# A change to a kernel

A Trainium2 kernel in raw Bass. Each change is traced through the code before it is run; then its result is given, and at the end why.

## The inputs

From the reference program:

~~~python
kernel_name = 'mk_conv_seq_d2_conv_nchw96_r4_490bd8'
~~~

The reference program's inputs, by name, type and shape:

~~~text
x: float32 [4, 24, 64, 64]
L0_conv_rpb_table: float32 [225, 3]
L0_conv_qkv_w: float32 [72, 24]
L0_conv_qkv_b: float32 [72]
L0_conv_proj_w: float32 [24, 24]
L0_conv_proj_b: float32 [24]
L0_conv_norm1_g: float32 [24]
L0_conv_norm1_b: float32 [24]
L0_conv_norm2_g: float32 [24]
L0_conv_norm2_b: float32 [24]
L0_conv_pin_w: float32 [126, 24]
L0_conv_dw_w: float32 [126, 1, 3, 3]
L0_conv_pout_w: float32 [24, 63]
L1_conv_w1: float32 [24, 24]
L1_conv_b1: float32 [24]
L1_conv_g1: float32 [24]
L1_conv_be1: float32 [24]
L1_conv_m1: float32 [24]
L1_conv_v1: float32 [24]
L1_conv_wg: float32 [48, 48]
L1_conv_bg: float32 [48]
L1_conv_gg: float32 [48]
L1_conv_beg: float32 [48]
L1_conv_mg: float32 [48]
L1_conv_vg: float32 [48]
L1_conv_w2: float32 [24, 48]
L1_conv_b2: float32 [24]
L1_conv_g2: float32 [24]
L1_conv_be2: float32 [24]
L1_conv_m2: float32 [24]
L1_conv_v2: float32 [24]
L1_conv_wf1: float32 [96, 24]
L1_conv_bf1: float32 [96]
L1_conv_wf2: float32 [24, 96]
L1_conv_bf2: float32 [24]
~~~

## The kernel

This version passes the check below. Parts that the changes do not touch are left out, as marked.

~~~python
from contextlib import ExitStack
import concourse.bass as bass
from concourse import mybir
F32 = mybir.dt.float32
F32R = mybir.dt.float32r
ALU = mybir.AluOpType
ACT = mybir.ActivationFunctionType
AX = mybir.AxisListType
B, C, H, W = 4, 24, 64, 64
NT = H * W
WS, SHIFT = 8, 4
NH, HD = 3, 8
HID = 63
BC = B * C
# ... lines 15 to 20 stand in the diff
KX = BC + 1 + NREG
TOK = CH // 128
GR = TOK * 4
SPLIT = C // 2
STACKS = ((0, SPLIT), (SPLIT, C))
RS = 9 * SPLIT
MASKED = -100.0
LN_EPS, BN_EPS = 1e-5, 1e-5
PACK = {
    "eye": (128, 128), "wq": (KX, 128), "wk": (KX, 128), "wv": (KX, BC), "scales": (128, 4),
    "vecs": (BC, 14), "vecs_g": (128, 5), "vecs_x": (128, 12),
# ... lines 32 to 40 stand in the diff
    PACK_AT[_name] = _at
    _at += _c
PACK_W = _at
PACK_LOADS = (0, PACK_AT["rpb"], PACK_AT["wproj"], PACK_W)
(V_N1G, V_N1B, V_B1, V_G1, V_BE1, V_M1, V_V1, V_B2, V_G2, V_BE2, V_M2, V_V2, V_BF2, V_BNEPS) = range(14)
# ... lines 46 to 51 stand in the diff
def build(nc, xw, xt, feat, pack, out):
    scratch = nc.dram_tensor("scratch", [B, PAD + C * NT + PAD], F32, kind="Internal").ap()
    with ExitStack() as ctx:
        def sb(stack, name, shape, dt=F32):
            return stack.enter_context(nc.sbuf_tensor(name, shape, dt))
        def sem(name):
            return ctx.enter_context(nc.semaphore(name))
        psum = ctx.enter_context(nc.psum_tensor("psum", [128, 8 * 512], F32))
        def bank(n, cols=512):
            return psum[:, 512 * n:512 * n + cols]
# ... lines 62 to 76 left out
        x1s = sb(ctx, "x1s", [BC, 2, 8, W])
        xin = sb(ctx, "xin", [BC, RING, CH])
        ot = sb(ctx, "ot", [128, 2, TOK * BC])
        mt = sb(ctx, "mt", [BC + 1, CH])
        rz = sb(ctx, "rz", [128, 2, 12, 2])
        mx = sb(ctx, "mx", [128, 2, 4 * NH])
        def wt(name, c0=0, c1=None):
            r, c = PACK[name]
            a = PACK_AT[name]
            return pk[0:r, a + c0:a + (c if c1 is None else c1)]
        def vec(n):
            return wt("vecs", n, n + 1)
        def vec_x(n):
            return wt("vecs_x", n, n + 1)
        wca, wcb = wt("pina"), wt("pinb")
        until_x2 = ExitStack()
        x1 = sb(until_x2, "x1", [128, H, W])
# ... lines 94 to 97 left out
        att.enter_context(nc.sbuf_tensor("under", [128, (40960 - 22528) // 4], F32))
# ... lines 99 to 112 left out
        x2 = sb(late, "x2", [128, NT])
# ... lines 114 to 116 left out
        wmin = sb(late, "wmin", [128, H, 2])
        x3 = sb(late, "x3", [128, 2, CH])
        yo = sb(late, "yo", [128, 2, CH])
        late.enter_context(nc.sbuf_tensor("rest", [128, (32768 - 27648) // 4], F32))
        whole = ExitStack()
        gated = sb(whole, "gated", [128, 2, NT])
        whole.close()
        near = sb(late, "near", [128, NRING, 8, W])
        gg = sb(late, "gg", [128, 2, 2, CH])
# ... lines 126 to 128 left out
        gf = sb(hidden, "gf", [F4, 2, B, CH])
# ... lines 130 to 133 left out
        stacked = [sta[:, 1, :], stb[:, 1, :]]
        x_in = [sem(f"x_in{n}") for n in range(RING)]
        channels_in = [sem(f"channels_in{n}") for n in range(RING)]
        rows_in, first_in, rpb_in, weights_in = (sem(n) for n in ("rows_in", "first_in", "rpb_in", "weights_in"))
        values_zeroed, value_ones, filled, biased_ready, zeros_ready = (
            sem(n) for n in ("values_zeroed", "value_ones", "filled", "biased_ready", "zeros_ready"))
        roots_ready, folding, folded = sem("roots_ready"), sem("folding"), sem("folded")
        shift_made, shift_ready = sem("shift_made"), sem("shift_ready")
        sum_ready, mean_ready, cen_ready, sqr_ready, ssq_ready, var_ready, rstd_ready, xhat_ready, xs_turned, \
            xs_ready = (sem(n) for n in ("sum_ready", "mean_ready", "cen_ready", "sqr_ready", "ssq_ready", "var_ready",
                                         "rstd_ready", "xhat_ready", "xs_turned", "xs_ready"))
        x1_turned, sum2_ready, cen2_ready, sqr2_ready, ssq2_ready, var2_ready, rstd2_ready = (
            sem(n) for n in ("x1_turned", "sum2_ready", "cen2_ready", "sqr2_ready", "ssq2_ready", "var2_ready",
                             "rstd2_ready"))
        logs_ready, logs2_ready = sem("logs_ready"), sem("logs2_ready")
        gained_ready, norm2_ready, y_ready = sem("gained_ready"), sem("norm2_ready"), sem("y_ready")
        y_stored = [sem(f"y_stored{par}") for par in range(2)]
        x1_stored = [sem(f"x1_stored{par}") for par in range(2)]
        q_made, k_made, stq_ready, kmv_ready = (sem(n) for n in ("q_made", "k_made", "stq_ready", "kmv_ready"))
        v_made, val_ready = sem("v_made"), sem("val_ready")
        scores_made, max_ready, diff_ready, turned, probs_ready, mixed = (
            sem(n) for n in ("scores_made", "max_ready", "diff_ready", "turned", "probs_ready", "mixed"))
        rz_ready, ot_ready, out_turned, mt_ready, projected, x1s_ready = (
            sem(n) for n in ("rz_ready", "ot_ready", "out_turned", "mt_ready", "projected", "x1s_ready"))
        bordered, edged = ([sem(f"{name}{n}") for n in range(2)] for name in ("bordered", "edged"))
        pads_in, stack_in = sem("pads_in"), [[[sem(f"stack_in{n}{b}{h}") for h in range(2)] for b in range(B)]
                                      for n in range(2)]
        conv_made, gelu_ready, gated_ready = sem("conv_made"), sem("gelu_ready"), sem("gated_ready")
# ... lines 162 to 168 stand in the diff
        near_in = [sem(f"near_in{n}") for n in range(NRING)]
        near_in_pool, last_stored = sem("near_in_pool"), sem("last_stored")
        stored = [sem(f"stored{par}") for par in range(2)]
        S1, T1, S2, T2, SG, TG, BF = 0, 1, 2, 3, 4, 5, 6
        R1, RG, R2, L1, LG, L2 = 9, 10, 11, 12, 13, 14
        def col(n, rows=BC):
            return small[0:rows, n:n + 1]
        def wait(eng, s, count):
            if isinstance(count, int) and count <= 0:
                return
# ... lines 179 to 188 stand in the diff
            return 16 * (1 if par else 3) * (b + 1)
        def x1_count(par, b):
            return 16 * (4 if par else 5) * (b + 1)
        def store_y(queue, m):
            b, i = divmod(m, 2)
            queue.wait_ge(y_ready, m + 1)
            tokens = scratch[b, PAD:PAD + C * NT].rearrange("(t c) -> t c", c=C)
            def rows_of(row, groups):
                part = tokens[W * row:W * (row + 8 * groups)]
                return part.rearrange("(g p k) c -> p g (k c)", g=groups, k=TOK)
            def half_of(row):
                return tokens[W * row:W * (row + 4)].rearrange("(p k) c -> p (k c)", k=TOK)
            done = y_stored[i]
            if i:
                queue.dma_start(rows_of(32 - SHIFT, 4), ytok[:, 1]).then_inc(done, 16)
            else:
                queue.dma_start(rows_of(8 - SHIFT, 3), ytok[:, 0, 1:4]).then_inc(done, 16)
                queue.dma_start(half_of(H - SHIFT), ytok[0:64, 0, 0]).then_inc(done, 16)
                queue.dma_start(half_of(0), ytok[64:128, 0, 0]).then_inc(done, 16)
        def load_stack(queue, b, h, paced=False):
            half = NT // 2
            for n in range(2):
                c0, c1 = STACKS[n]
                for y in range(3):
                    if paced and (n or y):
                        at, before = divmod(3 * n + y - 1, 3)
                        queue.wait_ge(stack_in[at][b][h], 16 * (before + 1))
                    src = scratch[b]
                    off = PAD + (y - 1) * W - 1 + c0 * NT + half * h
                    src = bass.AP(src.tensor, src.offset + off, [[NT, c1 - c0], [1, 3], [half // 2, 2], [1, half // 2]])
                    dst = stack(n, b)[y:RS:3, half * h:half * h + half].rearrange("p (q n) -> p q n", q=2)
                    queue.dma_start(dst, src).then_inc(stack_in[n][b][h], 16)
        def near_count(c):
            return 64 * ((c + 3) // NRING) - (32 if c % NRING == 1 else 0)
        def place_near(queue, c, images, done):
            queue.wait_ge(h_doubled, NCH)
            queue.wait_ge(near_ready, 2 * (c + 1))
            lanes = near[:, c % NRING].rearrange("p r w -> p (r w)")
            for b in images:
                at = 32 * (LANE[b] ^ 1)
                queue.dma_start(chunk(stacked[b // 2], c)[at:at + C], lanes[32 * LANE[b]:32 * LANE[b] + C])\
                    .then_inc(done, 16)
        out_rows = out.rearrange("b c h w -> (b c) (h w)")
        def store_result(queue, c, images, done):
            queue.wait_ge(yo_ready, c + 1)
# ... lines 234 to 239 stand in the diff
            p0, p1, p2, p3 = PACK_LOADS
            def load_tokens(m):
                if m >= RING:
                    sp.wait_ge(cen_ready, m - RING + 1)
                sp.dma_start(xtok[:, m % RING], xt[:, GR * C * m:GR * C * (m + 1)]).then_inc(x_in[m % RING], 16)
            def load_channels(m):
                if m >= RING:
                    sp.wait_ge(x1s_ready, m - RING + 1)
                sp.dma_start(xin[:, m % RING], chunk(xw, m)).then_inc(channels_in[m % RING], 16)
            def store_x1(m):
                b, i = divmod(m, 2)
# ... lines 251 to 257 stand in the diff
                        sp.dma_start(dst[:, H - SHIFT:H], src[:, 0:SHIFT]).then_inc(x1_stored[i], 16)
                        sp.dma_start(dst[:, 0:8 - SHIFT], src[:, SHIFT:8]).then_inc(x1_stored[i], 16)
                    else:
                        sp.dma_start(dst[:, r0:r0 + 8], src).then_inc(x1_stored[i], 16)
            def wait_for_y(b):
                for par in range(2):
                    sp.wait_ge(y_stored[par], y_count(par, b))
            load_tokens(0)
            sp.dma_start(pk[:, p0:p1], pack[:, p0:p1]).then_inc(first_in, 16)
            sp.dma_start(xs[BC:KX, :, :], feat.rearrange("k (i n) -> k i n", i=2)).then_inc(rows_in, 16)
            load_tokens(1)
            sp.dma_start(pk[:, p1:p2], pack[:, p1:p2]).then_inc(rpb_in, 16)
            load_tokens(2)
            sp.dma_start(pk[:, p2:p3], pack[:, p2:p3]).then_inc(weights_in, 16)
# ... lines 272 to 274 left out
            sp.dma_start(bass.AP(scratch.tensor, 0, [[2 * PAD + C * NT, B], [PAD + C * NT, 2], [1, PAD]]),
                         feat[1:2, 0:2 * B * PAD].rearrange("o (b e n) -> (o b) e n", b=B, e=2))\
                .then_inc(pads_in, 16)
            for m in range(NCH):
                if m + RING < NCH:
                    load_tokens(m + RING)
                if m >= 3:
                    store_y(sp, m - 3)
# ... lines 283 to 286 left out
                if m in (4, 6):
                    if m == 4:
                        sp.wait_ge(pads_in, 16)
                    b = m // 2 - 2
                    wait_for_y(b)
                    load_stack(sp, b, 0, False)
                if m in (5, 7):
                    load_stack(sp, m // 2 - 2, 1, False)
            store_y(sp, 5)
            wait_for_y(2)
            sp.wait_ge(scores_made, 4 * NCH)
            load_stack(sp, 2, 0)
            store_x1(6)
            store_y(sp, 6)
            store_y(sp, 7)
            load_stack(sp, 2, 1)
            store_x1(7)
            wait_for_y(3)
            sp.wait_ge(conv_made, NCH // 2)
            load_stack(sp, 3, 0)
            sp.wait_ge(conv_made, NCH)
            load_stack(sp, 3, 1)
# ... lines 309 to 316 stand in the diff
        def _(pool):
            g = nc.gpsimd
            g.memset(val[:], 0.0).then_inc(values_zeroed, 1)
            pool.wait_ge(values_zeroed, 1)
            blocks = val.rearrange("k a t p j h c -> k (a t p j h) c")
# ... lines 322 to 327 left out
            g.memset(x1[:, :, :], 0.0).then_inc(x1_zeroed, 1)
            def centre(m):
                pool.wait_ge(sum_ready, m + 1)
                g.tensor_scalar(mean[:, :], sums[:, 0, :], 1.0 / C, None, ALU.mult).then_inc(mean_ready, 1)
# ... lines 332 to 334 left out
            def first_norm(m):
                pool.wait_ge(rstd_ready, m + 1)
                pool.wait_ge(xs_turned, m)
                g.tensor_tensor(xhat[:, :, :].rearrange("p k (r c) -> p (k r) c", c=C), cen[:, m % 2],
                                rstd[:, 0, :].unsqueeze(2).to_broadcast([128, GR, C]), ALU.mult).then_inc(xhat_ready, 1)
            def gain(m):
                par = m % 2
                pool.wait_ge(cen2_ready, m + 1)
                wait(pool, norm2_ready, m)
                g.tensor_tensor(gained[:, :, :], cen2[:, par],
                                wt("gain2").unsqueeze(1).to_broadcast([128, GR, C]), ALU.mult)\
                    .then_inc(gained_ready, 1)
            def second_norm(m):
                b, par = divmod(m, 2)
# ... lines 349 to 354 left out
                g.tensor_tensor(cen2[:, par], gained[:, :, :],
                                rstd[:, 1, :].unsqueeze(2).to_broadcast([128, GR, C]), ALU.mult).then_inc(norm2_ready, 1)
                pool.wait_ge(norm2_ready, m + 1)
                if b:
                    pool.wait_ge(y_stored[par], y_count(par, b - 1))
# ... lines 360 to 363 left out
            def edges(b, h):
                rows = slice(H // 2 * h, H // 2 * h + H // 2)
                for n in range(2):
# ... lines 367 to 373 left out
                    mask(image[:, rows, W - 1:W], 1).then_inc(edged[n], 1)
            def subtract_max(t):
                pool.wait_ge(max_ready, t + 1)
                wait(pool, turned, t - 1)
# ... lines 378 to 408 left out
            edges(1, 0)
            gain(7)
            second_norm(7)
            edges(1, 1)
            for b in (2, 3):
# ... lines 414 to 421 stand in the diff
            def make_q(m):
                pe.wait_ge(xs_ready, m + 1)
                if m < 2:
                    pe.wait_ge(rows_in, 16)
                mm(bank(6), wt("wq"), xs[:, m % 2, :], start=True, stop=True).then_inc(q_made, 1)
            def make_k(m):
                wait(pe, x1s_ready, m - 2)
                mm(bank(7), wt("wk"), xs[:, m % 2, :], start=True, stop=True).then_inc(k_made, 1)
            def make_v(m, at=6):
                if m:
                    pe.wait_ge(stq_ready, m + 1)
                for t in range(TOK):
                    for c in range(4):
                        l = mm(bank(at)[32 * c:32 * c + 32, BC * t:BC * t + BC],
                               xs[:, m % 2, 128 * t + 32 * c:128 * t + 32 * c + 32], wt("wv"), start=True, stop=True)
                l.then_inc(v_made, 1)
            def turn_xhat(m, at=6):
                pe.wait_ge(xhat_ready, m + 1)
                for k in range(TOK):
                    l = nc.tensor.transpose(bank(at)[0:BC, 128 * k:128 * k + 128], xhat[:, k, :], wt("eye"))
                l.then_inc(xs_turned, 1)
            def turn_x1(m):
                pe.wait_ge(x1s_ready, m + 1)
                rows = x1s[:, m % 2].rearrange("b r w -> b (r w)").rearrange("b (p k) -> b k p", k=TOK)
                for k in range(TOK):
                    l = nc.tensor.transpose(bank(6)[:, BC * k:BC * k + BC], rows[:, k, :],
                                            wt("eye", 0, BC)[0:BC])
                l.then_inc(x1_turned, 1)
            def scores(t):
                m, pair = divmod(t, 4)
                if pair == 0:
                    pe.wait_ge(stq_ready, m + 1)
                    pe.wait_ge(kmv_ready, NH * (m + 1))
                wait(pe, biased_ready, t)
                for w in range(2):
                    n = 2 * pair + w
                    for b in range(B):
                        p, j = divmod(b, 2)
                        rows = slice(32 * b, 32 * b + 32)
# ... lines 461 to 464 left out
            def turn(t):
                pe.wait_ge(diff_ready, t + 1)
                wait(pe, probs_ready, t)
                for k in range(2 * NH):
                    for j in range(2):
                        rows = slice(64 * j, 64 * j + 64)
# ... lines 471 to 474 left out
            def mix(m, l):
                t, half = 4 * m + l, l // 2
                if l == 0:
                    pe.wait_ge(val_ready, m + 1)
                if l % 2 == 0:
                    wait(pe, ot_ready, 2 * m + half - 1)
                pe.wait_ge(probs_ready, t + 1)
                o = bank(4 + half)
                for k in range(2 * NH):
                    p, h = divmod(k, NH)
                    at = VW * (6 * (l % 2) + k)
# ... lines 486 to 497 left out
            def project(m):
                pe.wait_ge(mt_ready, m + 1)
                mm(bank(7)[0:BC], wt("wproj"), mt[:, :], start=True, stop=True).then_inc(projected, 1)
            def convolve(u):
# ... lines 502 to 505 left out
                wait(pe, gated_ready, u - 3)
                mm(bank(u % 4), wca, chunk(stack(0, b), c), start=True, stop=False)
                mm(bank(u % 4), wcb, chunk(stack(1, b), c), start=False, stop=True).then_inc(conv_made, 1)
# ... lines 509 to 547 left out
            for n in range(4):
                mm(bank(7, 2 * NH * WT), pt[:, 0, 0, 0:128], pt[:, 0, 0, :], start=True, stop=True)
# ... lines 550 to 558 left out
            turn(0)
            scores(2)
            pe.wait_ge(weights_in, 16)
            pe.wait_ge(filled, 1)
            for m in range(NCH):
# ... lines 564 to 578 stand in the diff
            project(7)
            convolve(3)
            pe.wait_ge(cen2_ready, NCH - 1)
            turn_x1(7)
            for u in range(4, B * NCH):
                convolve(u)
                c = u - (B - 1) * NCH
# ... lines 586 to 594 left out
            def grapher_in_first():
                for p in range(2):
                    mm(bank(p), wt("wgh", 128 * p, 128 * p + 128), chunk(stacked[0], 0), start=True, stop=False)
                pe.wait_ge(near_ready, 2)
                for p in range(2):
                    mm(bank(p), wt("wgx", 128 * p, 128 * p + 128), near[:, 0].rearrange("p r w -> p (r w)"),
                       start=False, stop=True).then_inc(wg_made, 1)
            def grapher_in(c):
                pe.wait_ge(near_in[c % NRING], near_count(c))
                if c == 1:
                    pe.wait_ge(near_in_pool, 32)
                wait(pe, gg_ready, 2 * c)
                for p in range(2):
                    for g in range(2):
                        rows, cols = slice(64 * g, 64 * g + 64), slice(64 * (g ^ p), 64 * (g ^ p) + 64)
                        l = mm(bank(p)[cols], wt("wg", 64 * p, 64 * p + 64)[rows], chunk(stacked[p], c)[rows],
                               start=True, stop=True)
# ... lines 612 to 648 stand in the diff
            a = nc.scalar.activation
            def square(k, m):
                centred, consumed, done = ((cen_ready, ssq_ready, sqr_ready), (cen2_ready, ssq2_ready, sqr2_ready))[k]
                act.wait_ge(centred, m + 1)
                wait(act, consumed, m)
                a(sqr[:, k], (cen2 if k else cen)[:, m % 2], ACT.Square).then_inc(done, 1)
            def take_xs(m, at=6):
                act.wait_ge(xs_turned, m + 1)
                wait(act, v_made, m - 1)
                a(xs[0:BC, m % 2, :], bank(at)[0:BC], ACT.Identity, bias=vec(V_N1B), scale=vec(V_N1G))\
                    .then_inc(xs_ready, 1)
            def take_q(m):
                act.wait_ge(q_made, m + 1)
                wait(act, scores_made, 4 * (m - 1))
                a(stq[:, m % 2, :], bank(6), ACT.Copy, scale=wt("scales", 3, 4)).then_inc(stq_ready, 1)
            def take_k(m, heads):
                act.wait_ge(k_made, m + 1)
                wait(act, scores_made, 4 * (m - 1))
                for h in heads:
                    dst, src, own = keys_of(h, m % 2)
                    a(dst, src, ACT.Copy, scale=own).then_inc(kmv_ready, 1)
            def take_v(m, at=6):
                act.wait_ge(v_made, m + 1)
                wait(act, mixed, 4 * (m - 1))
                if m < 2:
                    act.wait_ge(value_ones, 1)
                for w in range(2):
                    rows = slice(64 * w, 64 * w + 64)
                    dst = val[rows, m % 2].rearrange("k t p j h c -> k (t p j h) c")[:, :, HD * w:HD * w + HD]
                    l = a(dst, bank(at)[rows, 0:TOK * BC].rearrange("k (x d) -> k x d", d=HD), ACT.Copy)
                l.then_inc(val_ready, 1)
            def take_out(m):
                act.wait_ge(out_turned, m + 1)
                wait(act, projected, m)
                if m == 0:
                    act.wait_ge(filled, 1)
                a(mt[0:BC, :], bank(7)[0:BC], ACT.Copy).then_inc(mt_ready, 1)
            def exps(t):
                act.wait_ge(turned, t + 1)
                wait(act, mixed, t - 1)
# ... lines 689 to 720 left out
            def root(k, m):
                summed, logged, used, done = ((ssq_ready, logs_ready, xhat_ready, rstd_ready),
                                              (ssq2_ready, logs2_ready, norm2_ready, rstd2_ready))[k]
                act.wait_ge(summed, m + 1)
                a(logs[:, k, :], squares[:, k, :], ACT.Ln, bias=vec_x(X_BNEPS), scale=1.0 / C).then_inc(logged, 1)
                act.wait_ge(logged, m + 1)
                wait(act, used, m)
                a(rstd[:, k, :], logs[:, k, :], ACT.Exp, scale=-0.5).then_inc(done, 1)
# ... lines 729 to 735 left out
            a(col(L1, 128), vec_x(X_V1), ACT.Ln, bias=vec_x(X_BNEPS))
            a(col(L2, 128), vec_x(X_V2), ACT.Ln, bias=vec_x(X_BNEPS))
            a(col(LG, 128), wt("vecs_g", 4, 5), ACT.Ln, bias=vec_x(X_BNEPS)).then_inc(roots_ready, 1)
# ... lines 739 to 744 left out
            a(col(R1, 128), col(L1, 128), ACT.Exp, scale=-0.5)
            a(col(R2, 128), col(L2, 128), ACT.Exp, scale=-0.5)
            a(col(RG, 128), col(LG, 128), ACT.Exp, scale=-0.5).then_inc(roots_ready, 1)
            exps(0)
            for m in range(NCH):
                attend(m)
# ... lines 751 to 757 stand in the diff
                a(gel[:, u % 4, :], bank(u % 4)[0:64], ACT.Gelu).then_inc(gelu_ready, 1)
            act.wait_ge(folded, 1)
            square(1, 6)
            gelu_c(0)
            take_out(7)
            gelu_c(1)
            for u in range(2, B * NCH):
# ... lines 765 to 767 left out
                c = u - (B - 1) * NCH
# ... lines 769 to 771 left out
            normed(NCH - 1)
            def gelu_g(c):
                wait(act, w2_made, c - 1)
                for p in range(2):
                    act.wait_ge(wg_made, 2 * c + p + 1)
# ... lines 777 to 786 stand in the diff
            act.wait_ge(shift_ready, 1)
            for c in range(NCH):
                if c + 1 < NCH:
                    gelu_g(c + 1)
                gelu_f(c)
        @block.vector
        def _(dve):
            v = nc.vector
            def add_up(k, m):
                if k == 0:
                    dve.wait_ge(x_in[m % RING], 16 * (m // RING + 1))
                    wait(dve, cen_ready, min(m, 2))
                    wait(dve, mean_ready, m - 2)
                    src, done = xtok[:, m % RING].rearrange("p (g c) -> p g c", c=C), sum_ready
                else:
                    dve.wait_ge(x1_turned, m + 1)
                    wait(dve, cen2_ready, m)
                    src, done = bank(6)[:, 0:TOK * BC].rearrange("p (g c) -> p g c", c=C), sum2_ready
                v.tensor_reduce(sums[:, k, :], src, AX.X, ALU.add).then_inc(done, 1)
                return src
            def centre(k, m):
                src = add_up(k, m)
                summed, done, dst = ((sum_ready, cen_ready, cen), (sum2_ready, cen2_ready, cen2))[k]
                if k:
                    wait(dve, y_ready, m - 1)
                dve.wait_ge(summed, m + 1)
                v.scalar_tensor_tensor(dst[:, m % 2], sums[:, k, :].unsqueeze(2).to_broadcast([128, GR, C]), -1.0 / C,
                                       src, ALU.mult, ALU.add).then_inc(done, 1)
            def variance(k, m):
                squared_, summed, logged = ((sqr_ready, ssq_ready, logs_ready), (sqr2_ready, ssq2_ready, logs2_ready))[k]
                dve.wait_ge(squared_, m + 1)
                wait(dve, logged, min(m, NCH - 2))
                if k and m == NCH - 1:
                    dve.wait_ge(var2_ready, 1)
                v.tensor_reduce(squares[:, k, :], sqr[:, k], AX.X, ALU.add).then_inc(summed, 1)
                if k and m >= NCH - 2:
                    dve.wait_ge(summed, m + 1)
                    wait(dve, rstd2_ready, m)
                    v.tensor_scalar(var[:, k, :], squares[:, k, :], 1.0 / C, LN_EPS, ALU.mult, ALU.add)\
                        .then_inc(var2_ready, 1)
            def normalise(m):
                dve.wait_ge(rstd_ready, m + 1)
                wait(dve, xs_turned, m)
# ... lines 830 to 832 left out
            def row_max(t):
                slot = t % 2
                dve.wait_ge(scores_made, t + 1)
                wait(dve, diff_ready, t - 1)
# ... lines 837 to 843 left out
            def divide(m, half):
# ... lines 845 to 847 left out
                v.reciprocal(rz[:, half], o[:, :, 2 * HD:VW]).then_inc(rz_ready, 1)
                dve.wait_ge(rz_ready, g + 1)
                wait(dve, out_turned, m - 1)
                v.tensor_tensor(ot[:, m % 2, 2 * BC * half:2 * BC * (half + 1)]
                                .rearrange("p (n w d) -> p n w d", w=2, d=HD),
                                o[:, :, 0:2 * HD].rearrange("p n (w d) -> p n w d", d=HD),
                                rz[:, half].unsqueeze(3).to_broadcast([128, 12, 2, HD]), ALU.mult).then_inc(ot_ready, 1)
            def residual(m):
                b, par = divmod(m, 2)
                dve.wait_ge(projected, m + 1)
                dve.wait_ge(channels_in[m % RING], 16 * (m // RING + 1))
                if b:
                    dve.wait_ge(x1_stored[par], x1_count(par, b - 1))
                    dve.wait_ge(x1_turned, m - 1)
                src = bank(7)[0:BC].rearrange("p (w r s) -> p w r s", r=WS, s=WS)
                add = xin[:, m % RING].rearrange("p (w r s) -> p w r s", r=WS, s=WS)
                dst = x1s[:, par]
# ... lines 865 to 880 left out
            def fold_grapher():
# ... lines 882 to 884 left out
                v.tensor_tensor(wt("wgh"), wt("wgh"), wt("wgx"), ALU.add).then_inc(signed, 1)
                for n in range(2):
                    v.scalar_tensor_tensor(wt("wg", 64 * n, 64 * n + 64), wt("wg_near", 64 * n, 64 * n + 64),
                                           wt("sign", n, n + 1), wt("wg", 64 * n, 64 * n + 64), ALU.mult, ALU.add)
            def fold_taps():
# ... lines 890 to 892 left out
                v.tensor_tensor(wcb, wcb, wt("dwb"), ALU.mult).then_inc(folded, 1)
# ... lines 894 to 934 left out
            for h in range(NH):
                dst, src, own = keys_of(h, 0)
                v.tensor_scalar(dst, src, own, None, ALU.mult).then_inc(kmv_ready, 1)
# ... lines 938 to 944 left out
                attend(m)
            def gate(u):
                b, c = divmod(u, NCH)
                dve.wait_ge(gelu_ready, u + 1)
                v.tensor_tensor(gated[64 * (b % 2):64 * (b % 2) + 64, b // 2, c * CH:(c + 1) * CH],
# ... lines 950 to 968 stand in the diff
                    dve.wait_ge(near_in[c % NRING], near_count(c - NRING))
                    if c == NRING + 1:
                        dve.wait_ge(near_in_pool, 32)
                for q in range(2):
                    wm = wmin[:, 8 * c:8 * c + 8, :].rearrange("p (r q) x -> p q r x", q=2)[:, q]
                    v.tensor_tensor(near[:, c % NRING].rearrange("p (r q) (w x) -> p q r w x", q=2, x=2)[:, q],
                                    hmin[:, q, :].rearrange("p (w x) -> p w x", x=2).unsqueeze(1)
                                    .to_broadcast([128, 4, W // 2, 2]),
                                    wm.unsqueeze(2).to_broadcast([128, 4, W // 2, 2]), ALU.min)\
                        .then_inc(near_ready, 1)
            def second_residual(n):
                dve.wait_ge(pout_made, n + 1)
# ... lines 981 to 988 stand in the diff
            variance(1, 6)
            gate(0)
            residual(7)
            gate(1)
            gate(2)
# ... lines 994 to 996 left out
            for u in range(4, B * NCH):
                gate(u)
                c = u - (B - 1) * NCH
# ... lines 1000 to 1003 left out
            second_residual(NCH - 1)
            for n in range(NCH - 3, NCH):
                column_minima(n)
            dve.wait_ge(pout_made, NCH)
            v.tensor_tensor(hmin[:, :, :], hacc[:, 0:2], hacc[:, 2:4], ALU.min).then_inc(hmin_ready, 1)
# ... lines 1009 to 1015 stand in the diff
            def add_shortcut(c):
# ... lines 1017 to 1032 stand in the diff
    return nc
def lay_out(a):
    import numpy as np
    f = np.float32
    def stack_rows():
        return [(slice(3 * z + y, RS, 9), y, z) for y in range(3) for z in range(3)]
    x = np.roll(a["x"], (WS - SHIFT, -SHIFT), axis=(2, 3))
    x = x.reshape(B, C, 2, 2, 2, WS, 4, 2, WS).transpose(0, 2, 3, 4, 6, 7, 1, 5, 8)
# ... lines 1041 to 1045 left out
    region = np.broadcast_to(2 * below + beyond, (2, 4, 2, WS, WS)).reshape(2 * CH)
    feat = np.zeros((1 + NREG, 2 * CH), f)
# ... lines 1048 to 1052 left out
    for b in range(B):
        rows = slice(C * b, C * b + C)
        p["wq"][rows, 32 * b:32 * b + C] = qkv_w[0:C].T
        p["wk"][rows, 32 * b:32 * b + C] = qkv_w[C:2 * C].T
        p["wv"][rows, rows] = qkv_w[2 * C:].T
        p["wq"][BC, 32 * b:32 * b + C] = qkv_b[0:C]
        p["wk"][BC, 32 * b:32 * b + C] = qkv_b[C:2 * C]
        p["wv"][BC, rows] = qkv_b[2 * C:]
        pair, j = divmod(b, 2)
        p["wk"][BC, 32 * b + C:32 * b + C + NREG] = MASKED
        for r in range(NREG):
            at = 2 * (r // 2 if pair == 0 else 0) + (r % 2 if j == 1 else 0)
            p["wq"][BC + 1 + r, 32 * b + C + at] = 1.0
            p["wk"][BC + 1 + r, 32 * b + C + at] = -MASKED
            p["scales"][32 * b + C + r, :] = 1.0
        for i in range(NH):
            p["scales"][32 * b + HD * i:32 * b + HD * i + HD, i] = 1.0
        p["scales"][32 * b:32 * b + C, 3] = HD ** -0.5
        for h in range(NH):
            at = 2 * HD * (NH * pair + h) + HD * j
# ... lines 1073 to 1079 stand in the diff
        wg_h, wg_x = a["L1_conv_wg"][:, 0:C].T, a["L1_conv_wg"][:, C:].T
        p["wgh"][lane:lane + C, at:at + G2], p["wgx"][lane:lane + C, at:at + G2] = wg_h, wg_x
        p["wg"][lane:lane + C, 64 * pair:64 * pair + G2] = wg_h
# ... lines 1083 to 1091 stand in the diff
                p["vecs_x"][wide, n] = a["L1_conv_" + name]
    p["vecs_x"][:, X_BNEPS] = BN_EPS
    y, z = np.divmod(np.arange(WT), WS)
    at = (y[:, None] - y[None, :] + WS - 1) * (2 * WS - 1) + z[:, None] - z[None, :] + WS - 1
    p["rpb"][:] = np.tile(a["L0_conv_rpb_table"][at].transpose(0, 2, 1)[:, :, None], (2, 1, 2, 1)).reshape(128, 2 * NH * WT)
# ... lines 1097 to 1100 left out
    for n, name in enumerate(per_channel):
        p["vecs"][:, n] = np.tile(a[name], B)
    p["gain2"][:], p["shift2"][:] = a["L0_conv_norm2_g"], a["L0_conv_norm2_b"]
    p["vecs"][:, V_BNEPS] = BN_EPS
    for n, name in enumerate(["bg", "gg", "beg", "mg", "vg"]):
        for at in (0, 64):
            p["vecs_g"][at:at + G2, n] = a["L1_conv_" + name]
    p["bf1"][:, 0] = a["L1_conv_bf1"]
    pin, taps = a["L0_conv_pin_w"], a["L0_conv_dw_w"].reshape(2 * HID, 9)
    for part in range(2):
        outs, src = slice(64 * part, 64 * part + HID), slice(HID * part, HID * part + HID)
        for n, (weights, taps_of) in enumerate((("pina", "dwa"), ("pinb", "dwb"))):
            for rows, y, z in stack_rows():
                p[weights][rows, outs] = pin[src, slice(*STACKS[n])].T
                p[taps_of][rows, outs] = taps[None, src, 3 * y + z]
    p["wf2"][:, 0:C] = a["L1_conv_wf2"].T
    for rows, y, z in stack_rows():
        p["edge"][rows] = (z != 0, z != 2, y != 0, y != 2)
# ... lines 1119 to 1122 left out
def kernel(**inputs):
# ... lines 1124 to 1129 left out
    out = nc.dram_tensor("out", (B, C, H, W), F32, kind="ExternalOutput").ap()
    build(nc, *args, out)
    return run_bass_kernel_spmd(nc, [arrays], core_ids=[0]).results[0]["out"]
~~~

## The check

Each version is built for the chip and then run in the instruction-level simulator with its race detector on. The run must end, and the outputs must be finite and agree with the reference within bounds. A version can fail by a data race, a semaphore race, a deadlock, NaN or inf, wrong values, a read of memory that it has not written, or a refusal by the build. The simulator fills memory that was never written with NaN and refuses most reads of bytes that still belong to an earlier tile.

## Change 1, to the kernel above

~~~diff
--- before.py
+++ after.py
@@ -15,6 +15,7 @@
 G2 = 2 * C
 F4 = 4 * C
 CH = 512
+HALF = CH // 2
 NCH = NT // CH
 WT = WS * WS
 NREG = 4
@@ -32,9 +33,9 @@
     "rpb": (128, 2 * NH * WT),
     "wproj": (BC + 1, BC), "gain2": (128, C), "shift2": (128, C), "edge": (RS, 4),
     "bf1": (F4, 1), "pina": (RS, 128), "pinb": (RS, 128), "dwa": (RS, 128), "dwb": (RS, 128),
-    "pout": (128, 128), "w1": (128, 128), "wg_near": (128, 2 * 64), "wg": (128, 2 * 64), "sign": (128, 2),
+    "pout": (128, 32), "w1": (128, 32), "wg_near": (128, 2 * 64), "wg": (128, 2 * 64), "sign": (128, 2),
     "wgh": (128, 256), "wgx": (128, 256),
-    "w2": (128, 128), "wf1": (128, F4), "wf2": (F4, 32),
+    "w2": (128, 32), "wf1": (128, F4), "wf2": (F4, 32),
 }
 PACK_AT, _at = {}, 0
 for _name, (_r, _c) in PACK.items():
@@ -46,6 +47,7 @@
 (X_B2, X_G2, X_BE2, X_M2, X_V2, X_BF2, X_BNEPS, X_B1, X_G1, X_BE1, X_M1, X_V1) = range(12)
 LANE = (0, 2, 1, 3)
 NRING = 4
+OUT_BANKS = (6, 7)
 PAD = 128
 VW = 2 * HD + 2
 RING = 4
@@ -162,7 +164,7 @@
         pout_made, x2_ready, w1_made, h_ready = sem("pout_made"), sem("x2_ready"), sem("w1_made"), sem("h_ready")
         h_doubled = sem("h_doubled")
         gg_ready, gf_ready, x1_zeroed = sem("gg_ready"), sem("gf_ready"), sem("x1_zeroed")
-        hpart_ready, hmin_ready = sem("hpart_ready"), sem("hmin_ready")
+        hpart_ready, hmin_ready, wmin_ready = sem("hpart_ready"), sem("hmin_ready"), sem("wmin_ready")
         near_ready, wg_made, signed = sem("near_ready"), sem("wg_made"), sem("signed")
         w2_made, x3_ready, wf1_made, wf2_made, yo_ready = (
             sem(n) for n in ("w2_made", "x3_ready", "wf1_made", "wf2_made", "yo_ready"))
@@ -179,10 +181,18 @@
             eng.wait_ge(s, count)
         def chunk(buf, n):
             return buf[:, bass.ts(n, CH)]
-        def own_rows(p):
-            return slice(64 * p, 64 * p + 64)
-        def other_rows(p):
-            return slice(64 * (1 - p), 64 * (1 - p) + 64)
+        def half_of(buf, n, half):
+            return buf[:, n * CH + HALF * half:n * CH + HALF * (half + 1)]
+        def lanes(r):
+            return slice(32 * r, 32 * r + 32)
+        def halfrows(r):
+            return slice(64 * r, 64 * r + 64)
+        def lane_at(b, n, half):
+            return b ^ ((n + half) % 2)
+        def two_banks(a, c0):
+            return psum.rearrange("p (k s) -> p k s", s=512)[:, a:a + 2, c0:c0 + HALF]
+        def by_halves(buf, n):
+            return chunk(buf, n).rearrange("p (k s) -> p k s", k=2)
         def keys_of(h, par):
             return (kmv[:, par, :, h, :], bank(7).rearrange("k (w n) -> k w n", n=WT), wt("scales", h, h + 1))
         def y_count(par, b):
@@ -234,6 +244,12 @@
             for b in images:
                 queue.dma_start(out_rows[C * b:C * b + C, c * CH:(c + 1) * CH], yo[32 * b:32 * b + C, c % 2, :])\
                     .then_inc(done, 16)
+        def store_last(queue, half, images, done):
+            c = NCH - 1
+            queue.wait_ge(yo_ready, c + 1 + half)
+            for b in images:
+                queue.dma_start(half_of(out_rows, c, half)[C * b:C * b + C],
+                                yo[32 * b:32 * b + C, c % 2, HALF * half:HALF * (half + 1)]).then_inc(done, 16)
         block = ctx.enter_context(nc.Block())
         @block.sync
         def _(sp):
@@ -251,7 +267,8 @@
                 sp.wait_ge(x1s_ready, m + 1)
                 for g in range(4):
                     src, r0 = x1s[C * g:C * g + C, i], 32 * i + 8 * g - SHIFT
-                    dst = x1[32 * b:32 * b + C]
+                    lane = lane_at(b, 4 * i + g, 0)
+                    dst = x1[32 * lane:32 * lane + C]
                     if m == 0 and g == 0:
                         sp.wait_ge(x1_zeroed, 1)
                     if r0 < 0:
@@ -309,8 +326,9 @@
             place_near(sp, 1, (0, 1), near_in[1])
             for c in range(2, NCH):
                 place_near(sp, c, range(B), near_in[c % NRING])
-            store_result(sp, NCH - 1, (2, 3), last_stored)
-            sp.wait_ge(last_stored, 32)
+            store_last(sp, 0, (2, 3), last_stored)
+            store_last(sp, 1, range(B), last_stored)
+            sp.wait_ge(last_stored, 96)
             for par in range(2):
                 sp.wait_ge(stored[par], 16 * B * (NCH // 2) - 32 * par)
         @block.gpsimd
@@ -414,8 +432,9 @@
                 for h in range(2):
                     edges(b, h)
             place_near(pool, 1, (2, 3), near_in_pool)
-            for c in range(NCH):
-                store_result(pool, c, range(B) if c < NCH - 1 else (0, 1), stored[c % 2])
+            for c in range(NCH - 1):
+                store_result(pool, c, range(B), stored[c % 2])
+            store_last(pool, 0, (0, 1), stored[(NCH - 1) % 2])
         @block.tensor
         def _(pe):
             mm = nc.tensor.matmul
@@ -564,15 +583,22 @@
                 attend(m)
             def gated_out(n):
                 pe.wait_ge(gated_ready, (B - 1) * NCH + n + 1)
-                wait(pe, x2_ready, n - 1)
-                for p in range(2):
-                    l = mm(bank(4 + n % 2)[own_rows(p)], wt("pout", 64 * p, 64 * p + 64), chunk(gated[:, p, :], n),
-                           start=True, stop=True)
+                wait(pe, x2_ready, n)
+                for half in range(2):
+                    for b in range(B):
+                        p, j = divmod(b, 2)
+                        l = mm(bank(4 + half, HALF)[lanes(lane_at(b, n, half))], wt("pout")[halfrows(j)],
+                               half_of(gated[:, p, :], n, half)[halfrows(j)], start=True, stop=True)
                 l.then_inc(pout_made, 1)
             def first_product(n):
                 pe.wait_ge(x2_ready, n + 1)
-                wait(pe, h_doubled, n - 1)
-                mm(bank(6 + n % 2), wt("w1"), chunk(x2, n), start=True, stop=True).then_inc(w1_made, 1)
+                wait(pe, h_doubled, n)
+                for half in range(2):
+                    for b in range(B):
+                        rows = lanes(lane_at(b, n, half))
+                        l = mm(bank(6 + half, HALF)[lanes(LANE[b])], wt("w1")[rows], half_of(x2, n, half)[rows],
+                               start=True, stop=True)
+                l.then_inc(w1_made, 1)
             convolve(1)
             turn_out(7)
             convolve(2)
@@ -612,37 +638,53 @@
                     l.then_inc(wg_made, 1)
             def grapher_out(c):
                 wait(pe, x3_ready, c)
+                wait(pe, yo_ready, c - 1)
                 for p in range(2):
                     pe.wait_ge(gg_ready, 2 * c + p + 1)
-                    l = mm(bank(2)[own_rows(p)], wt("w2", 64 * p, 64 * p + 64), gg[:, c % 2, p, :],
-                           start=True, stop=True)
+                    for half in range(2):
+                        for j in range(2):
+                            rows = halfrows(j ^ p)
+                            l = mm(bank(OUT_BANKS[half], HALF)[lanes(lane_at(2 * p + j, c, half))], wt("w2")[rows],
+                                   gg[rows, c % 2, p, HALF * half:HALF * (half + 1)], start=True, stop=True)
                 l.then_inc(w2_made, 1)
             def mlp_in(c):
                 pe.wait_ge(x3_ready, c + 1)
                 wait(pe, gf_ready, 2 * c)
-                for b in range(B):
-                    rows = slice(32 * b, 32 * b + 32)
-                    l = mm(bank(3 + b)[0:F4], wt("wf1")[rows], x3[rows, c % 2, :], start=True, stop=True)
+                for r in range(B):
+                    l = mm(bank(2 + r)[0:F4], wt("wf1")[lanes(r)], x3[lanes(r), c % 2, :], start=True, stop=True)
+                l.then_inc(wf1_made, 1)
+            def mlp_in_last():
+                c = NCH - 1
+                wait(pe, gf_ready, 2 * c)
+                for half in range(2):
+                    pe.wait_ge(x3_ready, c + 1 + half)
+                    for r in range(B):
+                        l = mm(bank(2 + r)[0:F4, HALF * half:HALF * (half + 1)], wt("wf1")[lanes(r)],
+                               x3[lanes(r), c % 2, HALF * half:HALF * (half + 1)], start=True, stop=True)
                 l.then_inc(wf1_made, 1)
             def mlp_out(c):
                 wait(pe, yo_ready, c)
-                for b in range(B):
-                    if b % 2 == 0:
-                        pe.wait_ge(gf_ready, 2 * c + b // 2 + 1)
-                    l = mm(bank(7)[32 * b:32 * b + 32], wt("wf2"), gf[:, c % 2, b, :], start=True, stop=True)
-                l.then_inc(wf2_made, 1)
+                pe.wait_ge(x3_ready, c + 2 if c < NCH - 1 else NCH + 1)
+                for half in range(2):
+                    pe.wait_ge(gf_ready, 2 * c + half + 1)
+                    for b in range(B):
+                        l = mm(bank(OUT_BANKS[half])[lanes(b), HALF:CH], wt("wf2"),
+                               gf[:, c % 2, lane_at(b, c, half), HALF * half:HALF * (half + 1)], start=True, stop=True)
+                    l.then_inc(wf2_made, 1)
             mm(bank(3)[0:F4, 0:1], wt("wf1")[0:C], col(T2, C), start=True, stop=True).then_inc(shift_made, 1)
             grapher_in_first()
             pe.wait_ge(h_doubled, NCH)
             grapher_out(0)
             grapher_in(1)
             mlp_in(0)
-            for c in range(1, NCH):
+            for c in range(1, NCH - 1):
                 grapher_out(c)
-                if c + 1 < NCH:
-                    grapher_in(c + 1)
+                grapher_in(c + 1)
                 mlp_out(c - 1)
                 mlp_in(c)
+            grapher_out(7)
+            mlp_in_last()
+            mlp_out(6)
             mlp_out(7)
         @block.scalar
         def _(act):
@@ -751,7 +793,7 @@
             def normed(n):
                 act.wait_ge(w1_made, n + 1)
                 for x, done in zip(stacked, (h_ready, h_doubled)):
-                    a(chunk(x, n), bank(6 + n % 2), ACT.Identity, bias=col(T1, 128), scale=col(S1, 128)).then_inc(done, 1)
+                    a(by_halves(x, n), two_banks(6, 0), ACT.Identity, bias=col(T1, 128), scale=col(S1, 128)).then_inc(done, 1)
             def gelu_c(u):
                 act.wait_ge(conv_made, u + 1)
                 wait(act, gated_ready, u - 3)
@@ -777,10 +819,11 @@
                     a(gg[:, c % 2, p, :], bank(p), ACT.Gelu, bias=col(TG, 128), scale=col(SG, 128)).then_inc(gg_ready, 1)
             def gelu_f(c):
                 act.wait_ge(wf1_made, c + 1)
-                wait(act, wf2_made, c - 1)
+                wait(act, wf2_made, 2 * (c - 1))
                 for half in range(2):
-                    a(gf[:, c % 2, 2 * half:2 * half + 2, :],
-                      psum[0:F4, 512 * (3 + 2 * half):512 * (5 + 2 * half)].rearrange("p (b n) -> p b n", b=2),
+                    at = slice(HALF * half, HALF * (half + 1))
+                    a(gf[:, c % 2, :, at],
+                      psum[0:F4, 512 * 2:512 * 6].rearrange("p (b n) -> p b n", b=B)[:, :, at],
                       ACT.Gelu, bias=col(BF)).then_inc(gf_ready, 1)
             act.wait_ge(pout_made, NCH)
             gelu_g(0)
@@ -950,19 +993,21 @@
                                 bank(u % 4)[64:128], gel[:, u % 4, :], ALU.mult).then_inc(gated_ready, 1)
             def row_minima(n):
                 v.tensor_reduce(wmin[:, 8 * n:8 * n + 8, :],
-                                chunk(stacked[0], n).rearrange("p (r x q) -> p r q x", q=2, x=W // 2), AX.X, ALU.min)
+                                chunk(stacked[0], n).rearrange("p (r x q) -> p r q x", q=2, x=W // 2), AX.X, ALU.min)\
+                    .then_inc(wmin_ready, 1)
             def column_minima(n):
                 dve.wait_ge(h_ready, n + 1)
                 here = chunk(stacked[0], n).rearrange("p (r w) -> p r w", w=W)
                 v.tensor_tensor(hpart[:, :, :] if n else hacc[:, :, :], here[:, 0:4], here[:, 4:8], ALU.min)\
                     .then_inc(hpart_ready, 1)
-                if n < NCH - 3:
+                if n < 3:
                     row_minima(n)
                 if n:
                     dve.wait_ge(hpart_ready, n + 1)
                     v.tensor_tensor(hacc[:, :, :], hacc[:, :, :], hpart[:, :, :], ALU.min).then_inc(hmin_ready, 1)
                     dve.wait_ge(hmin_ready, n)
             def nearest(c):
+                dve.wait_ge(wmin_ready, c + 1)
                 if c == NRING:
                     dve.wait_ge(wg_made, 2)
                 elif c > NRING:
@@ -981,8 +1026,8 @@
                 if n == 0:
                     for par in range(2):
                         dve.wait_ge(x1_stored[par], x1_count(par, B - 1))
-                v.tensor_tensor(chunk(x2, n), bank(4 + n % 2),
-                                x1[:, 8 * n:8 * n + 8, :].rearrange("p r w -> p (r w)"), ALU.add)\
+                v.tensor_tensor(by_halves(x2, n), two_banks(4, 0),
+                                x1[:, 8 * n:8 * n + 8, :].rearrange("p (k r) w -> p k (r w)", k=2), ALU.add)\
                     .then_inc(x2_ready, 1)
             centre(1, 6)
             divide(7, 1)
@@ -1009,7 +1054,7 @@
             dve.wait_ge(hmin_ready, NCH)
             for c in range(3):
                 nearest(c)
-            for n in range(NCH - 3, NCH):
+            for n in range(3, 6):
                 row_minima(n)
             dve.wait_ge(shift_made, 1)
             v.tensor_tensor(col(BF), bank(3)[0:F4, 0:1], wt("bf1"), ALU.add).then_inc(shift_ready, 1)
@@ -1017,16 +1062,29 @@
                 par = c % 2
                 dve.wait_ge(w2_made, c + 1)
                 wait(dve, wf1_made, c - 1)
-                v.scalar_tensor_tensor(x3[:, par, :], bank(2), col(S2, 128), chunk(x2, c), ALU.mult, ALU.add)\
-                    .then_inc(x3_ready, 1)
+                src, dst, add = two_banks(6, 0), by_halves(x3[:, par, :], 0), by_halves(x2, c)
+                if c < NCH - 1:
+                    v.scalar_tensor_tensor(dst, src, col(S2, 128), add, ALU.mult, ALU.add).then_inc(x3_ready, 1)
+                else:
+                    for half in range(2):
+                        v.scalar_tensor_tensor(dst[:, half], src[:, half], col(S2, 128), add[:, half],
+                                               ALU.mult, ALU.add).then_inc(x3_ready, 1)
             def finish(c):
-                dve.wait_ge(wf2_made, c + 1)
                 wait(dve, stored[c % 2], 16 * B * (c // 2))
-                v.tensor_scalar(yo[:, c % 2, :], bank(7), vec_x(X_BF2), None, ALU.add).then_inc(yo_ready, 1)
+                src, dst = two_banks(6, HALF), by_halves(yo[:, c % 2, :], 0)
+                if c < NCH - 1:
+                    dve.wait_ge(wf2_made, 2 * (c + 1))
+                    v.tensor_scalar(dst, src, vec_x(X_BF2), None, ALU.add).then_inc(yo_ready, 1)
+                else:
+                    for half in range(2):
+                        dve.wait_ge(wf2_made, 2 * c + half + 1)
+                        v.tensor_scalar(dst[:, half], src[:, half], vec_x(X_BF2), None, ALU.add).then_inc(yo_ready, 1)
             for c in range(NCH):
                 add_shortcut(c)
                 if c + 3 < NCH:
                     nearest(c + 3)
+                if c < 2:
+                    row_minima(c + 6)
                 if c >= 1:
                     finish(c - 1)
             finish(7)
@@ -1073,7 +1131,7 @@
             p["wproj"][at:at + HD, rows] = a["L0_conv_proj_w"][:, HD * h:HD * h + HD].T
         p["wproj"][BC, rows] = a["L0_conv_proj_b"]
         wide = slice(32 * b, 32 * b + C)
-        p["pout"][64 * j:64 * j + HID, wide] = a["L0_conv_pout_w"].T
+        p["pout"][64 * j:64 * j + HID, 0:C] = a["L0_conv_pout_w"].T
         cols = slice(BC * pair + G2 * j, BC * pair + G2 * j + G2)
         lane, turned = 32 * LANE[b], 32 * (LANE[b] ^ 1)
         at = 128 * pair + 64 * (j ^ pair)
@@ -1083,9 +1141,8 @@
         for at, sign in ((lane, 1.0), (turned, -1.0)):
             p["wg_near"][at:at + C, 64 * pair:64 * pair + G2] = wg_x
             p["sign"][at:at + C, pair] = sign
-        p["w1"][wide, lane:lane + C] = a["L1_conv_w1"].T
-        at = 64 * (j ^ pair)
-        p["w2"][at:at + G2, wide] = a["L1_conv_w2"].T
+        p["w1"][wide, 0:C] = a["L1_conv_w1"].T
+        p["w2"][64 * j:64 * j + G2, 0:C] = a["L1_conv_w2"].T
         p["wf1"][wide] = a["L1_conv_wf1"].T
         for n, name in enumerate(["b2", "g2", "be2", "m2", "v2", "bf2", None, "b1", "g1", "be1", "m1", "v1"]):
             if name:
~~~

### Trace

1. The hunks in order.
- Constants: `HALF = 256`. `pout`, `w1`, `w2` shrink from 128 to 32 columns in the pack. `OUT_BANKS = (6, 7)`, new semaphore `wmin_ready`.
- Helpers `half_of`, `lanes`, `halfrows`, `lane_at`, `two_banks`, `by_halves` are added; `own_rows` and `other_rows` go.
- `store_last` splits the last result store by halves; `last_stored` target is 96.
- `store_x1` picks an `x1` lane by `lane_at`.
- PE: `gated_out` writes half banks 4 and 5, `first_product` half banks 6 and 7. `grapher_out` moves from bank 2 to the low halves of 6/7, `mlp_out` to their high halves, `mlp_in` to banks 2 to 5. `mlp_in_last` is new and the tail is reordered.
- ACT: `normed` reads two banks; `gelu_f` goes by column halves.
- DVE: `row_minima` is rescheduled and counted; `second_residual`, `add_shortcut`, `finish` use two banks.
- `lay_out` fills narrow `pout`, `w1`, `w2`.

2. Does the `x1` lane match its later reader? The store for k = 4i+g covers rows 8k-4 to 8k+3 in lane b^(k%2). Rows 8k-4 to 8k-1 are chunk k-1, half 1: `lane_at(b, k-1, 1)` = b^(k%2). Rows 8k to 8k+3 are chunk k, half 0: the same lane. For k = 0 the wrapped rows 60 to 63 are chunk 7, half 1: (7+1)%2 = 0, which matches. `x1_zeroed` is waited on before the first store, so partitions 24 to 31 of each lane are zero.

3. `gated_out(n)`: image b = 2p+j reads `gated[:, p]` rows 64j, with `pout[64j:64j+63, 0:C]` filled for both j. It writes bank 4+half, lane `lane_at(b, n, half)`. For n = 0, half 0 the lanes are 0,1,2,3; half 1 gives 1,0,3,2. All quadrants are written. `second_residual` adds x1 as `"p (k r) w -> p k (r w)", k=2`: r = 4 rows, 256 columns, matching shape and lanes.

4. Two row tiles (rows 0 and 64) write one bank. The Trainium skill's PSUM page, in its measurements, reports the collision when different row tiles hit one bank and one quadrant, while its quoted tiling guide allows different column tiles in one bank. Here each image in a bank has its own quadrant, so its column tile differs. `grapher_out` (rows 64(j^p)) and `first_product` (rows 32·lane, outputs 32·LANE[b]) also use four distinct quadrants per bank. `mlp_in` gives every row tile its own bank.

5. Reuse of banks 4/5: `wait(pe, x2_ready, n)` requires `second_residual(n-1)` complete. Can that cycle? `gated_out(n+1)` already needs gate 25+n. DVE finishes only `second_residual(NCH - 1)` after its loop, so the earlier ones are inside it; the exact loop lines are left out. With the one-chunk lag that this tail implies, `second_residual(n)` needs `pout_made` n+1, already issued. No cycle appears in the printed part.

6. `first_product(n)`: `x2_ready >= n+1`, `h_doubled >= n`, so both ACT reads of banks 6/7 for n-1 are over. `w1[wide, 0:C]` fills each lane, so any input lane works, and output lane LANE[b] keeps the stacked layout. `two_banks(6, 0)` is [128,2,256], as is `by_halves(x, n)`. Bank 7's former reader `residual(7)` precedes `second_residual(0)` on DVE, and VectorE is strict FIFO per the skill; `x2_ready` is waited on.

7. `grapher_in` leaves pair p, image j in rows 64(j^p) of bank p. `grapher_out` reads `gg[halfrows(j ^ p), c % 2, p]` with `w2` filled in both halves, and writes lane `lane_at(2p+j, c, half)`, the x2 lane. `add_shortcut` adds the same lanes.

8. Banks 6/7 now carry both w2 and wf2 results. Does DVE read one half of a bank while PE writes the other?
- c = 0: `grapher_out(0)` follows `h_doubled >= 8`, ACT being done.
- c = 1: `grapher_out(1)` waits x3_ready 1; no wf2 result exists yet. `mlp_out(0)` waits x3_ready 2, so `add_shortcut(1)` has read.
- c = 2: `grapher_out(2)` waits yo_ready 1, so `finish(0)` has read.
- c = 5: `mlp_out(4)` waits x3_ready 6; `grapher_out(6)` waits yo_ready 5.
- Last: `grapher_out(7)` waits x3_ready 7 and yo_ready 6. `mlp_in_last` waits x3_ready 8, then 9. Hence `mlp_out(6)` starts after both DVE halves. `mlp_out(7)` waits yo_ready 7.
- In `finish(7)` half 0, wf2_made 15, DVE reads bank 6 while PE writes bank 7. These are different banks.
Each group is a single start/stop matmul, so clearing written bits over the bank destroys no data.

9. Deadlock over that chain? DVE runs `add_shortcut(c)`, `nearest(c+3)`, `finish(c-1)`. `finish(c-1)` needs wf2_made 2c from `mlp_out(c-1)`, which needs x3_ready c+1, set by `add_shortcut(c)` before it. `grapher_out(c+1)` then needs yo_ready c, set by that finish. At the end, `finish(6)` needs 14, given by `mlp_out(6)` after `mlp_in_last`, whose needs are gf_ready 14 and x3_ready 9; `add_shortcut(7)` needs only w2_made 8 and wf1_made 6. It closes.

10. `mlp_in(c)` writes banks 2+r after gf_ready 2c, when ACT has read them. At c = 0, bank 2/3 gates, the `col(BF)` read of bank 3 and the bank 4/5 x2 reads are all earlier on DVE than x3_ready 1. `gelu_f` reads [96,4,256] from four banks and writes `gf[:, c % 2, :, at]`; wf2_made 2(c-1) covers both halves of `mlp_out(c-2)`. `mlp_out` selects gf index `lane_at(b, c, half)` and writes lane b, natural order for `yo`. `mlp_in_last` writes column halves with one final increment, to 8.

11. `wmin_ready`: column minima supply 1 to 3; `nearest(0..2)` need 1, 2, 3. `range(3, 6)` brings 6. Loop c = 0: `nearest(3)` needs 4, then count 7; c = 1: `nearest(4)` needs 5, then 8; c = 3: `nearest(6)` needs 7; c = 4: `nearest(7)` needs 8. Could `place_near(6)` overwrite stacked[0] before `row_minima(6)` reads it? It waits near_ready 14, from `nearest(6)`, which waits wmin_ready 7. Closed.

12. Stores: the pool sends 64 per chunk for c = 0 to 6. Finals: stored[0] = 256, stored[1] = 192+32 = 224, matching 256-32. `finish(7)` waits 192. `last_stored` is 32+64 = 96. `yo_ready` reaches 8 and 9 for the halves. The two queues cover images 0,1 (pool, half 0), 2,3 (sp, half 0) and all (sp, half 1): disjoint and complete.

13. Operands and names: `half_of` inside `store_y` and `lanes` inside `place_near` are local shadows, used only there. PSUM is read by ACT and DVE only, at most one PSUM input each. Tiles start at partitions 0/32/64/96. The pack only shrinks. Left-out lines might name removed helpers; nothing printed does.

14. No fault was found. The riskiest access is `mlp_out` writing the upper halves of banks 6/7 beside DVE reads of the lower halves; `pe.wait_ge(x3_ready, c + 2 ...)` closes it, with `wait(pe, yo_ready, c - 1)` for the reverse. Forecast: the version passes.

Verdict before the run: it passes the check (chance of passing: 87 in 100).

### Result

The version passed the check. It also gave the right result on a Trainium2 chip.

## Why change 1 passed

A near version failed with a data race:

~~~text
RaceCondition: Single-core race (core 0)
READ(wmin) without proper synchronization with prior op WRITE(wmin) which is DVE instruction #251, but this READ is only synchronized with DVE instructions through #246.
Prior Instruction I-4208 : DVE TensorReduce out=[dt.float32@wmin_set+48:[[128, 128], [1, 16]]] in=[dt.float32@sta_set+5632:[[8192, 128], [64, 8], [1, 2], [2, 32]]] op=AluOpType.min axis=AxisListType.X 
Current Instruction I-4215 : DVE TensorTensor out=[dt.float32@near_set+1536:[[2048, 128], [128, 4], [1, 64]]] in=[dt.float32@hmin_set:[[128, 128], [0, 4], [1, 64]], dt.float32@wmin_set+48:[[128, 128], [4, 4], [0, 32], [1, 2]]] op=AluOpType.min  update:S[near_ready]++1
~~~

From that version to this one (the hunks that bear on the fault; 9 others are left out):

~~~diff
--- before.py
+++ after.py
@@ -165,5 +165,5 @@
         h_doubled = sem("h_doubled")
         gg_ready, gf_ready, x1_zeroed = sem("gg_ready"), sem("gf_ready"), sem("x1_zeroed")
-        hpart_ready, hmin_ready = sem("hpart_ready"), sem("hmin_ready")
+        hpart_ready, hmin_ready, wmin_ready = sem("hpart_ready"), sem("hmin_ready"), sem("wmin_ready")
         near_ready, wg_made, signed = sem("near_ready"), sem("wg_made"), sem("signed")
         w2_made, x3_ready, wf1_made, wf2_made, yo_ready = (
@@ -994,5 +994,6 @@
             def row_minima(n):
                 v.tensor_reduce(wmin[:, 8 * n:8 * n + 8, :],
-                                chunk(stacked[0], n).rearrange("p (r x q) -> p r q x", q=2, x=W // 2), AX.X, ALU.min)
+                                chunk(stacked[0], n).rearrange("p (r x q) -> p r q x", q=2, x=W // 2), AX.X, ALU.min)\
+                    .then_inc(wmin_ready, 1)
             def column_minima(n):
                 dve.wait_ge(h_ready, n + 1)
@@ -1007,4 +1008,5 @@
                     dve.wait_ge(hmin_ready, n)
             def nearest(c):
+                dve.wait_ge(wmin_ready, c + 1)
                 if c == NRING:
                     dve.wait_ge(wg_made, 2)
~~~

The easiest break is `wmin` for chunk 3, a write and a read on the same DVE queue. The change moves `row_minima(3)` out of `column_minima`. It now runs in `for n in range(3, 6)`, after the `hmin_ready` waits. In the first trip of the last loop, `nearest(3)` reads its 16 values with only `row_minima(4)`, `row_minima(5)`, the `col(BF)` add and `add_shortcut(0)` between.

`dve.wait_ge(wmin_ready, c + 1)` asks for 4, and `row_minima(3)` supplies the fourth increment.

The near version lacks both the increment and the wait. Its message names the pair: the TensorReduce writing `wmin_set+48` (DVE #251), and I-4215 reading `wmin_set+48`, synchronized only through #246. 48 is 3 × 16, so this is chunk 3.

The checker's rule comes from the message: queue order alone does not order a read after a write. The Trainium skill's VectorE page also says that the DRAIN does not make this safe. It adds that one intervening DVE op removed the stale read in its measurement, so harm on a chip from the near version is doubtful; not run.

In the passing kernel before the change, `row_minima(3)` stood in `column_minima`, ahead of later `hmin_ready` waits, which covered it.

The trace in hindsight. The forecast was right. Step 11 decided it: its counts (1 to 3, then 6, 7 and 8, against needs of 4, 5, 7 and 8) recount correctly. It never states the same-queue read-after-write danger that makes the wait necessary, and step 14 ranks `mlp_out` as riskiest instead. Step 5 rested on left-out loop lines, as it says. Step 6 also leans on where `second_residual(0)` is called, which is not printed. Step 4 leaves out the tiling guide's sentence that different row tiles may not access one bank at the same time. The right result on the chip shows no harm from that in this run. The pass settles the left-out names in step 13 and the lag in step 5.

To carry over. When a change moves a VectorE producer later, past the waits that used to cover it, check that a VectorE wait that covers that producer (on its own increment or, as `hmin_ready` did before the change, on that of a later VectorE instruction, for example), or an explicit drain, comes between it and each VectorE reader of its output; queue order alone does not satisfy the race detector.
